# A change to a kernel

A Trainium2 kernel in Tile for eight cores. Each change is traced through the code before it is run; then its result is given, and at the end why.

## The inputs

From the reference program:

~~~python
kernel_name = 'mk_adj_ffn_d2_adj_r2_845830'
~~~

The reference program's inputs, by name, type and shape, before any split over the cores:

~~~text
x: bfloat16 [2048, 256]
adj: bfloat16 [2048, 2048]
L0_gnn_Wgcn1: bfloat16 [256, 256]
L0_gnn_bgcn1: bfloat16 [256]
L0_gnn_Wgcn12: bfloat16 [256, 256]
L0_gnn_bgcn12: bfloat16 [256]
L0_ffn_Wg: bfloat16 [256, 16]
L0_ffn_bg: bfloat16 [16]
L0_ffn_W1: bfloat16 [16, 256, 1024]
L0_ffn_b1: bfloat16 [16, 1024]
L0_ffn_W2: bfloat16 [16, 1024, 256]
L0_ffn_b2: bfloat16 [16, 256]
L0_ffn_gamma: bfloat16 [256]
L0_ffn_beta: bfloat16 [256]
L1_gnn_W: bfloat16 [256, 256]
L1_ffn_Wg: bfloat16 [256, 8]
L1_ffn_W1: bfloat16 [8, 256, 1024]
L1_ffn_b1: bfloat16 [8, 1024]
L1_ffn_W2: bfloat16 [8, 1024, 256]
L1_ffn_b2: bfloat16 [8, 256]
~~~

## The kernel

This version passes the check below.

~~~python
from concourse import bass, mybir
from concourse.masks import make_identity
BF = mybir.dt.bfloat16
F32 = mybir.dt.float32
I32 = mybir.dt.int32
A = mybir.AluOpType
AF = mybir.ActivationFunctionType
ET = mybir.EngineType
G = [list(range(8))]
CORES = ("core_a", "core_b", "hbm")
EPS = 1e-5
LOW, HIGH = -3.0e38, 3.0e38
LAYERS = {
    "L0": (16, 2, [(0, 0, 48), (1, 0, 48), (0, 48, 32), (1, 48, 32)], 80),
    "L1": (8, 1, [(0, 0, 48), (0, 48, 48), (0, 96, 32)], 128),
}
OPTIONAL = {"L0": {2: 0, 3: 1}, "L1": {2: 0}}
def input_shard_spec():
    s2 = (CORES, None)
    return {"x": s2, "adj": s2}
def float_bits(v):
    import struct
    return struct.unpack("<i", struct.pack("<f", v))[0]
def kernel(tc, ins, outs):
    nc = tc.nc
    with (
        tc.sbuf_pool(name="cst", bufs=1) as cst,
        tc.sbuf_pool(name="wk", bufs=2) as wk,
        tc.psum_pool(name="pmm", bufs=7) as pmm,
        tc.psum_pool(name="pwm", bufs=1) as pwm,
        tc.manual_schedule(engines={ET.PE, ET.DVE, ET.Activation, ET.SP}),
    ):
        def mm(shape, dt=F32):
            return pmm.tile(shape, dt, tag="mm", name="mm")
        def sb(shape, dt=F32, name=None):
            return cst.tile(shape, dt, name=name)
        x0 = sb([128, 2, 256], BF, "x0")
        nc.sync.dma_start(out=x0[:], in_=ins["x"].rearrange("(h p) d -> p h d", p=128))
        ad = [sb([128, 2, 512], BF, f"ad{c}") for c in range(4)]
        for c in range(4):
            nc.sync.dma_start(out=ad[c][:], in_=ins["adj"][:, c * 512:(c + 1) * 512].rearrange("(h p) j -> p h j", p=128))
        def wload(name):
            w = sb([128, 2, 256], BF, "w_" + name)
            nc.sync.dma_start(out=w[:], in_=ins[name].rearrange("(k p) d -> p k d", p=128))
            return w
        def bcast(name, n):
            t = sb([128, n], BF, "b_" + name)
            nc.sync.dma_start(out=t[:], in_=ins[name].rearrange("(o n) -> o n", o=1).broadcast_to([128, n]))
            return t
        wg1 = wload("L0_gnn_Wgcn1")
        gb1 = sb([1, 256], BF, "gb1")
        nc.sync.dma_start(out=gb1[:], in_=ins["L0_gnn_bgcn1"].rearrange("(o n) -> o n", o=1))
        wg2 = wload("L0_gnn_Wgcn12")
        gb2 = bcast("L0_gnn_bgcn12", 256)
        wgr = {}
        for L in LAYERS:
            E = LAYERS[L][0]
            wgr[L] = sb([128, 2, E], BF, "wg" + L)
            nc.sync.dma_start(out=wgr[L][:], in_=ins[L + "_ffn_Wg"].rearrange("(k p) e -> p k e", p=128))
        pid = nc.sync.partition_id()
        w1s = {L: sb([128, v[1], 2, 1024], BF, "w1" + L) for L, v in LAYERS.items()}
        w2s = {L: sb([128, v[1], 8, 256], BF, "w2" + L) for L, v in LAYERS.items()}
        def load_w1(L):
            el = LAYERS[L][1]
            for l in range(el):
                nc.sync.dma_start(out=w1s[L][:, l], in_=ins[L + "_ffn_W1"][bass.ds(pid * el + l, 1)].rearrange("e (k p) n -> p (e k) n", p=128))
        def load_w2(L, after):
            el = LAYERS[L][1]
            nc.gpsimd.tensor_copy(w2s[L][0:1, 0, 0, 0:1], after)
            nc.sync.dma_start(out=w2s[L][:], in_=ins[L + "_ffn_W2"][bass.ds(pid * el, el)].rearrange("e (m p) d -> p e m d", p=128))
        load_w1("L0")
        bg = bcast("L0_ffn_bg", 16)
        b1r, b2s = {}, {}
        for L, (E, el, _, _) in LAYERS.items():
            b1r[L] = sb([8 * el, 128], BF, "b1r" + L)
            for l in range(el):
                nc.sync.dma_start(out=b1r[L][8 * l:8 * l + 8, :],
                                  in_=ins[L + "_ffn_b1"][bass.ds(pid * el + l, 1), :].rearrange("e (m p) -> (e m) p", p=128))
            b2s[L] = sb([E, 256], BF, "b2" + L)
            nc.sync.dma_start(out=b2s[L][:], in_=ins[L + "_ffn_b2"][:, :])
        wgl = wload("L1_gnn_W")
        gam = bcast("L0_ffn_gamma", 256)
        bet = bcast("L0_ffn_beta", 256)
        wz = sb([128, 512], BF, "wz")
        nc.vector.memset(wz[:], 1.0)
        ones = wz[:, :128]
        idb = sb([128, 128], BF, "idb")
        make_identity(nc, idb[:])
        mhalf = sb([128, 4], F32, "mhalf")
        nc.vector.memset(mhalf[:], -0.5)
        idf = sb([128, 128], F32, "idf")
        nc.vector.tensor_copy(idf[:], idb[:])
        cmean = sb([128, 128], F32, "cmean")
        nc.vector.memset(cmean[:], 1.0 / 256)
        tri = sb([128, 128], BF, "tri")
        nc.gpsimd.memset(tri[:], 1.0)
        nc.gpsimd.affine_select(out=tri[:], in_=tri[:], compare_op=A.is_ge, fill=0.0, base=0,
                                pattern=[[1, 128]], channel_multiplier=-1)
        lgs = {L: sb([128, 2, v[0] + 6], F32, "lg" + L) for L, v in LAYERS.items()}
        for L in LAYERS:
            nc.vector.memset(lgs[L][:], LOW)
        pw = pwm.tile([128, 512], F32, name="pw")
        def warm(n, cols=512):
            for _ in range(n):
                nc.tensor.matmul(pw[:, :cols], ones, wz[:, :cols], start=True, stop=True)
        def tick(col, n):
            nc.tensor.matmul(pw[0:1, :16], col, idf[:, :16], start=True, stop=True)
            warm(n)
        def rsq(out, in_, n):
            nc.gpsimd.tensor_tensor(out, in_, mhalf[:, :n], A.pow)
        def stats(srcs, epsv, tag):
            st = wk.tile([128, 2, 6], F32, name="st")
            mv = wk.tile([128, 2, 2], F32, name="mv" + tag)
            ve = wk.tile([128, 2], F32, name="ve")
            rs = wk.tile([128, 2], F32, name="rs" + tag)
            for h in range(2):
                nc.vector.bn_stats(st[:, h], srcs[h])
            for h in range(2):
                nc.vector.bn_aggr(mv[:, h], st[:, h])
            if epsv is None:
                nc.vector.tensor_scalar(ve[:], mv[:, :, 1], EPS, None, A.add)
            else:
                nc.vector.tensor_tensor(ve[:], mv[:, :, 1], epsv, A.add)
            rsq(rs[:], ve[:], 2)
            return mv, rs
        def norm(out, src, mv, rs, h):
            nc.vector.tensor_scalar(out, src, mv[:, h, 0:1], rs[:, h:h + 1], A.subtract, A.mult)
        warm(6)
        AT = [sb([128, 2, 256], BF, f"AT{g}") for g in range(8)]
        pd = mm([128, 2])
        def at_group(g, eng):
            pt = mm([128, 2, 256], BF)
            for kk in range(2):
                for h in range(2):
                    o = (g % 2) * 256 + kk * 128
                    nc.tensor.transpose(pt[:, kk, h * 128:(h + 1) * 128], ad[g // 2][:, h, o:o + 128], idb[:])
            if eng == "v":
                nc.vector.tensor_copy(AT[g][:], pt[:])
            else:
                nc.scalar.copy(AT[g][:], pt[:])
        def deg_group(g):
            for h in range(2):
                for kk in range(2):
                    nc.tensor.matmul(pd[:, h:h + 1], AT[g][:, kk, h * 128:(h + 1) * 128], ones[:, 0:1],
                                     start=g == 0 and kk == 0 and h == 0, stop=g == 7 and kk == 1, skip_group_check=True)
        mv, rs = stats([x0[:, 0], x0[:, 1]], None, "a")
        at_group(0, "s")
        at_group(1, "s")
        hx = sb([128, 2, 256], BF, "hx")
        for h in range(2):
            norm(hx[:, h], x0[:, h], mv, rs, h)
        at_group(2, "v")
        at_group(3, "s")
        phx = mm([128, 2, 256], BF)
        for k in range(2):
            for h in range(2):
                nc.tensor.transpose(phx[:, k, h * 128:(h + 1) * 128], hx[:, h, k * 128:(k + 1) * 128], idb[:])
        hxT = sb([128, 2, 256], BF, "hxT")
        nc.vector.tensor_copy(hxT[:], phx[:])
        at_group(4, "v")
        deg_group(0)
        deg_group(1)
        at_group(5, "v")
        deg_group(2)
        deg_group(3)
        at_group(6, "s")
        at_group(7, "v")
        deg_group(4)
        deg_group(5)
        pS = [mm([128, 256]) for h in range(2)]
        for h in range(2):
            for k in range(2):
                nc.tensor.matmul(pS[h][:], hxT[:, k, h * 128:(h + 1) * 128], wg1[:, k], start=k == 0, stop=k == 1)
        deg_group(6)
        deg_group(7)
        degs = sb([128, 2, 2], F32, "degs")
        disb = sb([128, 2, 2], F32, "disb")
        dis, dis1 = disb[:, 0], disb[:, 1]
        nc.vector.tensor_copy(degs[:, 0], pd[:])
        rsq(dis, degs[:, 0], 2)
        nc.vector.tensor_scalar(degs[:, 1], pd[:], 1.0, None, A.add)
        def send_ag(name, parts, sb_out):
            with tc.collective(replica_groups=G, shared_outs=[t[:] for t in sb_out], sems=2) as cc:
                incs = [cc.remote_dma_broadcast_einops(sb_out[h][:], parts[h][:], remote_sem=cc.sems[h],
                                                       repeat="R p d -> S p R d") for h in range(2)]
                for h in range(2):
                    cc.wait_inc(cc.sems[h], incs[h], acquire=[sb_out[h][:]])
        def half_tiles(name, dt=F32):
            return [sb([128, 256], dt, f"{name}{h}") for h in range(2)]
        def ev_tiles(name):
            return [sb([128, 8, 256], BF, f"{name}{h}") for h in range(2)]
        wcs = {}
        for L in LAYERS:
            E = LAYERS[L][0]
            wf = sb([128, 2, E], F32, "wgf" + L)
            nc.scalar.copy(wf[:], wgr[L][:])
            wc = sb([128, 2, E], F32, "wgc" + L)
            pc = mm([128, E])
            for k in range(2):
                nc.tensor.matmul(pc[:], cmean[:], wf[:, k], start=k == 0, stop=k == 1)
            nc.vector.tensor_tensor(wc[:], wf[:], pc[:].unsqueeze(1).broadcast_to([128, 2, E]), A.subtract)
            wcs[L] = wc
        rdeg = sb([128, 2], F32, "rdeg")
        nc.vector.reciprocal(rdeg[:], degs[:, 0])
        s1 = half_tiles("s1", BF)
        nc.vector.tensor_scalar(s1[0][:], pS[0][:], dis[:, 0:1], None, A.mult)
        nc.scalar.activation(s1[1][:], pS[1][:], AF.Copy, scale=dis[:, 1:2])
        ev1 = ev_tiles("ev1")
        send_ag("g1", s1, ev1)
        pwt = mm([128, 2, 256], BF)
        for k in range(2):
            for d in range(2):
                nc.tensor.transpose(pwt[:, d, k * 128:(k + 1) * 128], wg2[:, k, d * 128:(d + 1) * 128], idb[:])
        w12T = sb([128, 2, 256], F32, "w12T")
        nc.scalar.copy(w12T[:], pwt[:])
        warm(2)
        rsq(dis1, degs[:, 1], 2)
        sdeg = sb([128, 2, 2], F32, "sdeg")
        nc.vector.tensor_tensor(sdeg[:, 0], degs[:, 0], dis, A.mult)
        xbs = half_tiles("xbs")
        for h in range(2):
            nc.vector.tensor_tensor(xbs[h][:], x0[:, h], gb2[:], A.add)
            nc.vector.tensor_scalar(xbs[h][:], xbs[h][:], sdeg[:, 0, h:h + 1], None, A.mult)
        pr = mm([1, 256])
        for h in range(2):
            nc.tensor.transpose(pr[:, h * 128:(h + 1) * 128], sdeg[:, 0, h:h + 1], idf[:])
        pwc = mm([128, 2, 16])
        for k in range(2):
            for d in range(2):
                nc.tensor.matmul(pwc[:, k], w12T[:, d, k * 128:(k + 1) * 128], wcs["L0"][:, d], start=d == 0, stop=d == 1)
        sdh = sb([1, 256], BF, "sdh")
        sdl = sb([1, 256], BF, "sdl")
        nc.vector.tensor_copy(sdh[:], pr[:])
        nc.vector.tensor_tensor(sdl[:], pr[:], sdh[:], A.subtract)
        def rows_T(rows):
            pt = [mm([128, 2, 128]) for h in range(2)]
            rT = [wk.tile([128, 2, 128], F32, name=f"rT{h}", bufs=1) for h in range(2)]
            for h in range(2):
                for k in range(2):
                    nc.tensor.transpose(pt[h][:, k], rows[h][:, k * 128:(k + 1) * 128], idf[:])
                nc.scalar.copy(rT[h][:], pt[h][:])
            return rT
        def rows_gate(L, pl, rT):
            for h in range(2):
                for k in range(2):
                    nc.tensor.matmul(pl[:, h], rT[h][:, k], wcs[L][:, k], start=h == 0 and k == 0, stop=False, skip_group_check=True)
        rT = rows_T(xbs)
        wch = sb([128, 2, 16], BF, "wch")
        wcl = sb([128, 2, 16], BF, "wcl")
        nc.vector.tensor_copy(wch[:], pwc[:])
        nc.vector.tensor_tensor(wcl[:], pwc[:], wch[:], A.subtract)
        epd = sb([128, 2, 2], F32, "epd")
        nc.vector.tensor_scalar(epd[:], degs[:], EPS, None, A.mult)
        nc.vector.tensor_tensor(sdeg[:, 1], degs[:, 1], dis1, A.mult)
        pz1 = [mm([128, 256]) for h in range(2)]
        for p in range(2):
            for r in range(8):
                for h in range(2):
                    nc.tensor.matmul(pz1[h][:], AT[r][:, p, h * 128:(h + 1) * 128], ev1[p][:, r],
                                     start=p == 0 and r == 0, stop=p == 1 and r == 7, skip_group_check=True)
            if p == 0:
                for h in range(2):
                    hs = slice(h * 128, (h + 1) * 128)
                    for sd in (sdh, sdl):
                        nc.tensor.matmul(pz1[h][:], sd[:, hs], gb1[:], start=False, stop=False, skip_group_check=True)
        h1 = half_tiles("h1", BF)
        nc.scalar.activation(h1[0][:], pz1[0][:], AF.Relu, scale=rdeg[:, 0:1])
        nc.vector.tensor_scalar(h1[1][:], pz1[1][:], rdeg[:, 1:2], 0.0, A.mult, A.max)
        load_w2("L0", ev1[1][0:1, 0, 0:1])
        ev2 = ev_tiles("ev2")
        send_ag("g2", h1, ev2)
        pz = [mm([128, 256]) for h in range(2)]
        pl = mm([128, 2, 16])
        rows_gate("L0", pl, rT)
        for h in range(2):
            nc.tensor.matmul(pz[h][:], idf[:], xbs[h][:], start=True, stop=False, skip_group_check=True)
        b1s = {}
        for L, (E, el, _, _) in LAYERS.items():
            pt = mm([128, 8 * el], BF)
            nc.tensor.transpose(pt[:], b1r[L][:], idb[:8 * el, :8 * el])
            b1s[L] = sb([128, 8 * el], F32, "b1" + L)
            nc.scalar.copy(b1s[L][:], pt[:])
        iot = {}
        starts = {}
        for v in LAYERS.values():
            for _, c0, cw in v[2]:
                starts[c0] = max(cw, starts.get(c0, 0))
        for c0, cw in starts.items():
            t = sb([128, cw, 8], BF, f"iota{c0}")
            nc.vector.memset(t[0:1, 0, 0:1], 0.0)
            nc.gpsimd.iota(t[:], pattern=[[1, cw], [0, 8]], base=1 + c0, channel_multiplier=0,
                           allow_small_or_imprecise_dtypes=True)
            iot[c0] = t
        slotg = sb([128, 8], F32, "slotg")
        nc.vector.memset(slotg[0:1, 0:1], 0.0)
        nc.gpsimd.iota(slotg[:], pattern=[[16, 8]], base=1, channel_multiplier=1, allow_small_or_imprecise_dtypes=True)
        blk = sb([128, 8], F32, "blk")
        nc.vector.memset(blk[:], -16.0)
        nc.gpsimd.affine_select(out=blk[:], in_=blk[:], compare_op=A.is_ge, fill=0.0, base=-16, pattern=[[-16, 8]],
                                channel_multiplier=1)
        sel = {}
        for L, (E, el, _, _) in LAYERS.items():
            for l in range(el):
                sp = sb([E, 8, 16], BF, f"sp{L}{l}")
                nc.scalar.copy(sp[:], idb[:E, l * 8:l * 8 + 8].unsqueeze(2).broadcast_to([E, 8, 16]))
                sg = sb([E, 8, 16], BF, f"sg{L}{l}")
                nc.scalar.copy(sg[:], idb[:E, :E].rearrange("p (r l) -> p l r", l=el)[:, l].unsqueeze(2).broadcast_to([E, 8, 16]))
                sel[L, l] = sp, sg
        def agg_T(ev, own, hook, fill):
            pa = [mm([128, 256]) for d in range(2)]
            warm(fill)
            aT = [wk.tile([128, 256], BF, name=f"aT{d}") for d in range(2)]
            for p in range(2):
                for dh in range(2):
                    for r in range(8):
                        nc.tensor.matmul(pa[dh][:], ev[p][:, r, dh * 128:(dh + 1) * 128], AT[r][:, p],
                                         start=p == 0 and r == 0, stop=p == 1 and r == 7, skip_group_check=True)
                if p == 0 and own is not None:
                    for dh in range(2):
                        for h in range(2):
                            nc.tensor.matmul(pa[dh][:, h * 128:(h + 1) * 128], own[h][:, dh * 128:(dh + 1) * 128], idb[:],
                                             start=False, stop=False, skip_group_check=True)
                    hook()
            nc.scalar.copy(aT[0][:], pa[0][:])
            nc.vector.tensor_copy(aT[1][:], pa[1][:])
            return aT
        def select(L, hook):
            E, el, units, cap = LAYERS[L]
            lg = lgs[L]
            m8 = wk.tile([128, 2, 8], F32, name="m8")
            mr = wk.tile([128, 2, E + 6], F32, name="mr" + L)
            mask = wk.tile([128, 2, E], BF, name="mask" + L)
            for h in range(2):
                nc.vector.max(m8[:, h], lg[:, h, :E])
            nc.vector.memset(m8[:, :, 2:8], LOW)
            for h in range(2):
                nc.vector.match_replace(mr[:, h], m8[:, h], lg[:, h], HIGH)
            nc.vector.tensor_tensor(mask[:], mr[:, :, :E], lg[:, :, :E], A.not_equal)
            hook(m8)
            pp = mm([128, 2, E])
            nc.tensor.matmul(pp[:, 0], tri[:], mask[:, 0], start=True, stop=True)
            nc.tensor.matmul(pp[:, 1], ones, mask[:, 0], start=True, stop=False)
            nc.tensor.matmul(pp[:, 1], tri[:], mask[:, 1], start=False, stop=True)
            pos = wk.tile([128, 2, el, 8], BF, name="pos" + L)
            nc.vector.tensor_tensor(pos[:], pp[:].rearrange("p h (d l) -> p h l d", l=el),
                                    mask[:].rearrange("p h (d l) -> p h l d", l=el), A.mult)
            return m8, mask, pos, pp
        def dispatch(L, pos, pp, f, mid):
            E, el, units, cap = LAYERS[L]
            nu = len(units)
            Ps, Xr, Xs = [], [], []
            for i, (l, c0, cw) in enumerate(units):
                Ps.append(wk.tile([128, 2, cw, 8], BF, name=f"P{i}", tag=f"P{i}", bufs=1))
                Xs.append(wk.tile([128, 8, 2 * cw + 2], BF, name=f"Xs{i}", tag=f"Xs{i}", bufs=1))
                Xr.append(sb([128, 8, 2 * cw + 2], BF, f"Xr{L}{i}"))
            with tc.collective(replica_groups=G, shared_outs=[t[:] for t in Xr], sems=nu) as cc:
                incs = []
                for i, (l, c0, cw) in enumerate(units):
                    for h in range(2):
                        nc.vector.tensor_tensor(Ps[i][:, h], iot[c0][:, :cw], pos[:, h, l].unsqueeze(1).broadcast_to([128, cw, 8]), A.is_equal)
                    nc.vector.tensor_copy(Xs[i][:, :, 2 * cw:], pp[:, 1].rearrange("p (d l) -> p l d", l=el)[:, l].unsqueeze(2).broadcast_to([128, 8, 2]))
                for i, (l, c0, cw) in enumerate(units):
                    if i == 2:
                        mid()
                    for k in range(2):
                        pxs = mm([128, cw, 8])
                        for h in range(2):
                            nc.tensor.matmul(pxs[:].rearrange("p c d -> p (c d)"), f[h][:, k * 128:(k + 1) * 128],
                                             Ps[i][:, h].rearrange("p c d -> p (c d)"), start=h == 0, stop=h == 1)
                        src = pxs[:].rearrange("p c d -> p d c")
                        dst = Xs[i][:, :, k * cw:(k + 1) * cw]
                        if i > 0 and k == 1:
                            nc.vector.tensor_copy(dst, src)
                        else:
                            nc.scalar.copy(dst, src)
                    incs.append(cc.remote_dma_broadcast_einops(Xr[i][:], Xs[i][:], remote_sem=cc.sems[i], rearrange="R p S f -> S p R f"))
                    if i > 0:
                        cc.wait_inc(cc.sems[i - 1], incs[i - 1], acquire=[Xr[i - 1][:]])
                cc.wait_inc(cc.sems[nu - 1], incs[nu - 1], acquire=[Xr[nu - 1][:]])
            pT = rows16_T(L, [pos[:, h].rearrange("p l d -> p (l d)") for h in range(2)], "pT")
            bp = mm([128, el, 256])
            for l in range(el):
                nc.tensor.matmul(bp[:, l], sel[L, l][0][:].rearrange("p r a -> p (r a)"), pT[:], start=True, stop=True)
            return bp, Xr
        def gate_exp(L, m8, nm, rs):
            E, el, units, cap = LAYERS[L]
            ex = wk.tile([128, 2, E], F32, name="ex" + L)
            sm = wk.tile([128, 2], F32, name="sm")
            for h in range(2):
                nc.scalar.activation(ex[:, h], lgs[L][:, h, :E], AF.Exp, bias=nm[:, h:h + 1],
                                     scale=1.0 if rs is None else rs[:, h:h + 1], accum_out=sm[:, h:h + 1])
            return ex, sm
        def gates(L, mask, ex, sm):
            E, el, units, cap = LAYERS[L]
            gt = wk.tile([128, 2, E], F32, name="gt" + L)
            rsm = wk.tile([128, 2], F32, name="rsm")
            nc.vector.reciprocal(rsm[:], sm[:])
            for h in range(2):
                nc.vector.scalar_tensor_tensor(gt[:, h], ex[:, h], rsm[:, h:h + 1], mask[:, h], A.mult, A.mult)
            gtb = wk.tile([128, 2, E], BF, name="gtb" + L)
            if L == "L1":
                tv = wk.tile([128, 2], F32, name="tv")
                nc.vector.reduce_sum(tv[:], gt[:], axis=mybir.AxisListType.X)
                nc.vector.tensor_scalar(tv[:], tv[:], 1e-6, None, A.add)
                nc.vector.reciprocal(tv[:], tv[:])
                for h in range(2):
                    nc.vector.tensor_scalar(gtb[:, h], gt[:, h], tv[:, h:h + 1], None, A.mult)
            else:
                nc.vector.tensor_copy(gtb[:], gt[:])
            return gtb
        def rows16_T(L, halves, name):
            E = LAYERS[L][0]
            pgt = mm([E, 256], BF)
            for h in range(2):
                nc.tensor.transpose(pgt[:, h * 128:(h + 1) * 128], halves[h], idb[:])
            gT = wk.tile([E, 256], BF, name=name + L)
            nc.scalar.copy(gT[:], pgt[:])
            return gT
        def gated_selection(L, bp, gtb):
            E, el, units, cap = LAYERS[L]
            copy = nc.scalar.copy if L == "L0" else nc.vector.tensor_copy
            ps = wk.tile([128, el, 256], BF, name="ps" + L, bufs=1)
            gs = wk.tile([128, el, 256], BF, name="gs" + L, bufs=1)
            made = []
            def first():
                copy(ps[:], bp[:])
                made.append(rows16_T(L, [gtb[:, h] for h in range(2)], "gT"))
            def second():
                bg = mm([128, el, 256])
                for l in range(el):
                    nc.tensor.matmul(bg[:, l], sel[L, l][1][:].rearrange("p r a -> p (r a)"), made[0][:], start=True, stop=True)
                copy(gs[:], bg[:])
            GTs, parts = [], []
            for i, (l, c0, cw) in enumerate(units):
                nq = cw // 16
                GT = wk.tile([128, nq, 256], BF, name=f"GT{i}", tag=f"GT{i}", bufs=1)
                for q in range(nq):
                    def part(l=l, q=q, g=c0 // 16 + q, GT=GT):
                        nc.vector.scalar_tensor_tensor(GT[:, q], ps[:, l], slotg[:, g:g + 1], gs[:, l], A.is_equal, A.mult)
                    parts.append(part)
                GTs.append(GT)
            return GTs, parts, first, second, made
        def overflow(L, cnt, pos, gtb, f, res, act):
            E, el, units, cap = LAYERS[L]
            n = nc.values_load(cnt[127:128, 0:1].bitcast(I32), min_val=0, max_val=float_bits(512.0))
            with tc.If(n > float_bits(cap + 0.5)):
                with tc.sbuf_pool(name="ov" + L, bufs=1) as ov:
                    over = ov.tile([128, 2, E], F32, name="over", bufs=1)
                    for h in range(2):
                        nc.vector.scalar_tensor_tensor(over[:, h].rearrange("p (d l) -> p l d", l=el), pos[:, h], cap + 0.5,
                                                       gtb[:, h].rearrange("p (d l) -> p l d", l=el), A.is_gt, A.mult)
                    fT = ov.tile([128, 2, 256], BF, name="fT", bufs=1)
                    pwb = pw[:].bitcast(BF)
                    for k in range(2):
                        for h in range(2):
                            o = k * 256 + h * 128
                            nc.tensor.transpose(pwb[:, o:o + 128], f[h][:, k * 128:(k + 1) * 128], idb[:])
                    nc.vector.tensor_copy(fT[:].rearrange("p k t -> p (k t)"), pwb[:, :512])
                    br = ov.tile([8 * E, 128], BF, name="br", bufs=1)
                    nc.sync.dma_start(out=br[:], in_=ins[L + "_ffn_b1"].rearrange("e (m p) -> (e m) p", p=128))
                    nc.tensor.transpose(pwb[:, :8 * E], br[:], idb[:8 * E, :8 * E])
                    ba = ov.tile([128, 8 * E], F32, name="ba", bufs=1)
                    nc.vector.tensor_copy(ba[:], pwb[:, :8 * E])
                    with tc.For_i(0, E, 1) as e:
                        we1 = ov.tile([128, 2, 1024], BF, name="we1")
                        we2 = ov.tile([128, 8, 256], BF, name="we2")
                        nc.sync.dma_start(out=we1[:], in_=ins[L + "_ffn_W1"][bass.ds(e, 1)].rearrange("o (k p) n -> p (o k) n", p=128))
                        nc.sync.dma_start(out=we2[:], in_=ins[L + "_ffn_W2"][bass.ds(e, 1)].rearrange("o (m p) d -> p (o m) d", p=128))
                        ht = ov.tile([128, 8, 256], BF, name="hto")
                        be = ov.tile([128, 8], F32, name="be")
                        oe = ov.tile([128, 2], F32, name="oe")
                        nc.vector.tensor_copy(be[:], ba[:, bass.ds(e * 8, 8)])
                        nc.vector.tensor_copy(oe[:].unsqueeze(2), over[:, :, bass.ds(e, 1)])
                        for m in range(8):
                            for k in range(2):
                                nc.tensor.matmul(pw[:, :256], we1[:, k, m * 128:(m + 1) * 128], fT[:, k], start=k == 0, stop=k == 1)
                            nc.scalar.activation(ht[:, m], pw[:, :256], act, bias=be[:, m:m + 1])
                        for h in range(2):
                            for m in range(8):
                                nc.tensor.matmul(pw[:, :256], ht[:, m, h * 128:(h + 1) * 128], we2[:, m], start=m == 0, stop=m == 7)
                            nc.vector.scalar_tensor_tensor(res[h][:], pw[:, :256], oe[:, h:h + 1], res[h][:], A.mult, A.add)
        def experts(L, Xr, bp, gtb, hi, res, act):
            E, el, units, cap = LAYERS[L]
            w1, w2, b1, b2 = w1s[L], w2s[L], b1s[L], b2s[L]
            GTs, parts, prep1, prep2, made = gated_selection(L, bp, gtb)
            optional = OPTIONAL[L]
            first, last = 0, 1
            nqs = [cw // 16 for _, _, cw in units]
            hts = [wk.tile([128, 8, nq, 8, 16], BF, name=f"ht{i}", tag=f"ht{i}", bufs=1) for i, nq in enumerate(nqs)]
            pieces = [(i, 0, nqs[i]) for i in (first, *optional)] + [(last, 0, 2), (last, 2, 3)]
            Yr = [sb([128, q1 - q0, 256], BF, f"Yr{L}{j}") for j, (i, q0, q1) in enumerate(pieces)]
            Ys = [wk.tile([128, q1 - q0, 256], BF, name=f"Ys{j}", tag=f"Ys{j}", bufs=1) for j, (i, q0, q1) in enumerate(pieces)]
            count = [0]
            rel = [wk.tile([128, 256], BF, name=f"rel{h}", bufs=1) for h in range(2)]
            reh = hi or [wk.tile([128, 256], BF, name=f"reh{h}", bufs=1) for h in range(2)]
            for h in range(2):
                if hi is None:
                    nc.gpsimd.tensor_copy(reh[h][:], res[h][:])
                nc.gpsimd.tensor_tensor(rel[h][:], res[h][:], reh[h][:], A.subtract)
            for j, (i, q0, q1) in enumerate(pieces):
                if i in optional:
                    nc.gpsimd.memset(Ys[j][:], 0.0)
            def ffn1(i, m, q0=0, q1=None):
                l, c0, cw = units[i]
                q1 = nqs[i] if q1 is None else q1
                bb = b1[:, l * 8 + m:l * 8 + m + 1]
                ps = mm([128, q1 - q0, 8, 16])
                for k in range(2):
                    rhs = Xr[i][:, :, k * cw + q0 * 16:k * cw + q1 * 16].rearrange("p s (q a) -> p q s a", a=16)
                    nc.tensor.matmul(ps[:], w1[:, l, k, m * 128:(m + 1) * 128], rhs, start=k == 0, stop=k == 1)
                dst = hts[i][:, m, q0:q1]
                if act == AF.Relu and (m in (2, 5, 7) or i in optional and m % 2):
                    nc.vector.tensor_scalar(dst, ps[:], bb, 0.0, A.add, A.max)
                else:
                    nc.scalar.activation(dst, ps[:], act, bias=bb)
                    if i == last and len(parts) > 4:
                        parts.pop(0)()
            def ffn2(j, q):
                i, q0, q1 = pieces[j]
                l = units[i][0]
                py = mm([128, 256])
                for m in range(8):
                    nc.tensor.matmul(py[:], hts[i][:, m, q].rearrange("p s a -> p (s a)"), w2[:, l, m], start=m == 0, stop=m == 7)
                if count[0] % 2 == 0 or act == AF.Gelu and i == first:
                    nc.vector.tensor_copy(Ys[j][:, q - q0], py[:])
                else:
                    nc.scalar.copy(Ys[j][:, q - q0], py[:])
                count[0] += 1
                if i not in optional and parts and len(parts) <= 4:
                    parts.pop(0)()
            for m in range(8):
                ffn1(first, m)
                if m == 2:
                    prep1()
                if m == 5:
                    prep2()
            most = {}
            for i, j in optional.items():
                cw = units[j][2]
                t = wk.tile([128, 1], F32, name=f"most{i}")
                nc.vector.reduce_max(t[:], Xr[j][:, :, 2 * cw], axis=mybir.AxisListType.X)
                most[i] = t
            for m in range(8):
                ffn1(last, m)
                if act == AF.Gelu and m in (2, 4, 6):
                    ffn2(0, m // 2 - 1)
            for i in optional:
                n = nc.values_load(most[i][127:128, 0:1].bitcast(I32), engines=(ET.PE, ET.DVE, ET.Activation),
                                   min_val=0, max_val=float_bits(512.0))
                (j,) = [j for j in range(len(pieces)) if pieces[j][0] == i]
                def rows16(q):
                    if q == nqs[i]:
                        return
                    with tc.If(n > float_bits(units[i][1] + 16 * q + 0.5)):
                        for m in range(8):
                            ffn1(i, m, q, q + 1)
                        ffn2(j, q)
                        rows16(q + 1)
                rows16(0)
            with tc.collective(replica_groups=G, shared_outs=[t[:] for t in Yr], sems=len(pieces)) as cc:
                incs = {}
                def send(j):
                    incs[j] = cc.remote_dma_broadcast_einops(Yr[j][:], Ys[j][:], remote_sem=cc.sems[j],
                                                             rearrange="R (S a) q d -> S (R a) q d")
                for j in range(1, len(pieces) - 2):
                    send(j)
                if act == AF.Relu:
                    for q in range(3):
                        ffn2(0, q)
                send(0)
                def combine(j):
                    i, q0, q1 = pieces[j]
                    cc.wait_inc(cc.sems[j], incs[j], acquire=[Yr[j][:]])
                    for h in range(2):
                        for q in range(q0, q1):
                            nc.tensor.matmul(po[h][:], GTs[i][:, q, h * 128:(h + 1) * 128], Yr[j][:, q - q0], start=False,
                                             stop=j == len(pieces) - 1 and q == q1 - 1, skip_group_check=True)
                for j in range(len(pieces) - 2, len(pieces)):
                    for q in range(*pieces[j][1:]):
                        ffn2(j, q)
                    send(j)
                while parts:
                    parts.pop(0)()
                po = [mm([128, 256]) for h in range(2)]
                gT = made[0]
                for h in range(2):
                    nc.tensor.matmul(po[h][:], idb[:], reh[h][:], start=True, stop=False, skip_group_check=True)
                    nc.tensor.matmul(po[h][:], idb[:], rel[h][:], start=False, stop=False, skip_group_check=True)
                    nc.tensor.matmul(po[h][:], gT[:, h * 128:(h + 1) * 128], b2[:], start=False, stop=False, skip_group_check=True)
                for j in range(1, len(pieces) - 2):
                    combine(j)
                combine(0)
                combine(len(pieces) - 2)
                combine(len(pieces) - 1)
            return po
        off = sb([128, 1], F32, "off")
        nc.vector.reduce_sum(off[:], blk[:], axis=mybir.AxisListType.X)
        nc.vector.tensor_scalar(slotg[:], slotg[:], off[:], None, A.add)
        aT = agg_T(ev2, None, None, 2)
        for dh in range(2):
            for h in range(2):
                nc.tensor.matmul(pz[h][:], aT[dh][:, h * 128:(h + 1) * 128], wg2[:, dh], start=False, stop=dh == 1,
                                 skip_group_check=True)
        for dh in range(2):
            for h in range(2):
                for w in (wch, wcl):
                    nc.tensor.matmul(pl[:, h], aT[dh][:, h * 128:(h + 1) * 128], w[:, dh], start=False,
                                     stop=dh == 1 and w is wcl, skip_group_check=True)
        warm(6)
        mv, rs = stats([pz[0][:], pz[1][:]], epd[:, 0], "b")
        tick(rs[:, 0:1], 3)
        for h in range(2):
            nc.vector.scalar_tensor_tensor(lgs["L0"][:, h, :16], pl[:, h], rs[:, h:h + 1], bg[:], A.mult, A.add)
        nmr = wk.tile([128, 2], F32, name="nmr")
        f0b = half_tiles("f0b", BF)
        nm = wk.tile([128, 2], F32, name="nm")
        def hook(m8):
            nc.vector.scalar_tensor_tensor(nmr[:], mv[:, :, 0], -1.0, rs[:], A.mult, A.mult)
            nc.vector.tensor_scalar(nm[:], m8[:, :, 0], -1.0, None, A.mult)
        m8, mask, pos, pp = select("L0", hook)
        for h in range(2):
            nc.scalar.activation(f0b[h][:], pz[h][:], AF.Identity, scale=rs[:, h:h + 1], bias=nmr[:, h:h + 1])
        ex, sm = gate_exp("L0", m8, nm, None)
        warm(4)
        cnt = wk.tile([128, 1], F32, name="cnt")
        f0 = half_tiles("f0")
        got = []
        def mid():
            nc.vector.reduce_max(cnt[:], pp[:, 1], axis=mybir.AxisListType.X)
            got.append(gates("L0", mask, ex, sm))
        bp, Xr = dispatch("L0", pos, pp, f0b, mid)
        gtb = got[0]
        for h in range(2):
            nc.scalar.activation(f0[h][:], pz[h][:], AF.Identity, scale=rs[:, h:h + 1], bias=nmr[:, h:h + 1])
        nc.gpsimd.tensor_copy(w1s["L1"][0:1, 0, 0, 0:1], Xr[3][0:1, 0, 0:1])
        load_w1("L1")
        load_w2("L1", Xr[3][0:1, 0, 0:1])
        warm(3)
        overflow("L0", cnt, pos, gtb, f0b, f0, AF.Relu)
        x1b = half_tiles("x1b")
        for h in range(2):
            nc.vector.scalar_tensor_tensor(x1b[h][:], pz[h][:], dis[:, h:h + 1], bet[:], A.mult, A.add)
        po = experts("L0", Xr, bp, gtb, f0b, f0, AF.Relu)
        mvc = wk.tile([128, 2, 2], F32, name="mvc")
        rsc = wk.tile([128, 2], F32, name="rsc")
        vec = wk.tile([128, 2], F32, name="vec")
        st = wk.tile([128, 2, 6], F32, name="st")
        x2 = half_tiles("x2")
        x2t = half_tiles("x2t")
        h2 = half_tiles("h2", BF)
        def half_stats(src, mvx, vex, rsx, h):
            nc.vector.bn_stats(st[:, h], src)
            nc.vector.bn_aggr(mvx[:, h], st[:, h])
            nc.vector.tensor_scalar(vex[:, h:h + 1], mvx[:, h, 1:2], EPS, None, A.add)
            rsq(rsx[:, h:h + 1], vex[:, h:h + 1], 1)
        warm(5)
        for h in range(2):
            half_stats(po[h][:], mvc, vec, rsc, h)
        tick(vec[:, 1:2], 5)
        for h in range(2):
            nc.vector.scalar_tensor_tensor(x2t[h][:], po[h][:], mvc[:, h, 0:1], gam[:], A.subtract, A.mult)
        mvd = wk.tile([128, 2, 2], F32, name="mvd")
        sc = wk.tile([128, 2], F32, name="sc")
        ved = wk.tile([128, 2], F32, name="ved")
        nb = wk.tile([128, 1], F32, name="nb")
        st = wk.tile([128, 2, 6], F32, name="st")
        def x2_half(h):
            nc.vector.scalar_tensor_tensor(x2[h][:], x2t[h][:], rsc[:, h:h + 1], x1b[h][:], A.mult, A.add)
        def x2_stats(h):
            nc.vector.bn_stats(st[:, h], x2[h][:])
            nc.vector.bn_aggr(mvd[:, h], st[:, h])
            nc.vector.tensor_scalar(ved[:, h:h + 1], mvd[:, h, 1:2], EPS, degs[:, 1, h:h + 1], A.add, A.mult)
            rsq(sc[:, h:h + 1], ved[:, h:h + 1], 1)
            tick(ved[:, h:h + 1], 4)
        x2_half(0)
        x2_stats(0)
        x2_half(1)
        nc.vector.scalar_tensor_tensor(nb[:], mvd[:, 0, 0:1], -1.0, sc[:, 0:1], A.mult, A.mult)
        nc.scalar.activation(h2[0][:], x2[0][:], AF.Identity, scale=sc[:, 0:1], bias=nb[:])
        x2_stats(1)
        norm(h2[1][:], x2[1][:], mvd, sc, 1)
        ev3 = ev_tiles("ev3")
        send_ag("g3", h2, ev3)
        x2s = half_tiles("x2s")
        for h in range(2):
            nc.vector.tensor_scalar(x2s[h][:], x2[h][:], sdeg[:, 1, h:h + 1], None, A.mult)
        pl = mm([128, 2, 8])
        rT = rows_T(x2s)
        aT = agg_T(ev3, h2, lambda: rows_gate("L1", pl, rT), 0)
        pzT = [mm([128, 256]) for j in range(2)]
        pz = [mm([128, 256]) for h in range(2)]
        for dh in range(2):
            for j in range(2):
                nc.tensor.matmul(pzT[j][:], wgl[:, dh, j * 128:(j + 1) * 128], aT[dh][:], start=dh == 0, stop=dh == 1)
        for dh in range(2):
            for h in range(2):
                nc.tensor.matmul(pz[h][:], aT[dh][:, h * 128:(h + 1) * 128], wgl[:, dh], start=dh == 0, stop=dh == 1)
        rT = [wk.tile([128, 256], F32, name=f"rTz{j}", bufs=1) for j in range(2)]
        nc.scalar.activation(rT[0][:], pzT[0][:], AF.Relu)
        nc.scalar.activation(rT[1][:], pzT[1][:], AF.Relu)
        for j in range(2):
            for h in range(2):
                nc.tensor.matmul(pl[:, h], rT[j][:, h * 128:(h + 1) * 128], wcs["L1"][:, j], start=False, stop=j == 1,
                                 skip_group_check=True)
        warm(4)
        u3 = half_tiles("u3")
        for h in range(2):
            nc.vector.scalar_tensor_tensor(u3[h][:], pz[h][:], 0.0, x2s[h][:], A.max, A.add)
        mv, rs = stats([u3[0][:], u3[1][:]], epd[:, 1], "e")
        nc.vector.tensor_copy(lgs["L1"][:, :, :8], pl[:])
        f1b = half_tiles("f1b", BF)
        nmr = wk.tile([128, 2], F32, name="nmr")
        nm = wk.tile([128, 2], F32, name="nm")
        def hook(m8):
            nc.vector.scalar_tensor_tensor(nmr[:], mv[:, :, 0], -1.0, rs[:], A.mult, A.mult)
            nc.vector.scalar_tensor_tensor(nm[:], m8[:, :, 0], -1.0, rs[:], A.mult, A.mult)
        m8, mask, pos, pp = select("L1", hook)
        for h in range(2):
            nc.scalar.activation(f1b[h][:], u3[h][:], AF.Identity, scale=rs[:, h:h + 1], bias=nmr[:, h:h + 1])
        ex, sm = gate_exp("L1", m8, nm, rs)
        warm(2)
        cnt = wk.tile([128, 1], F32, name="cnt")
        x3 = half_tiles("x3")
        got = []
        def mid():
            nc.vector.reduce_max(cnt[:], pp[:, 1], axis=mybir.AxisListType.X)
            got.append(gates("L1", mask, ex, sm))
        bp, Xr = dispatch("L1", pos, pp, f1b, mid)
        gtb = got[0]
        for h in range(2):
            nc.scalar.activation(x3[h][:], u3[h][:], AF.Copy, scale=dis1[:, h:h + 1])
        dm = wk.tile([128, 1], F32, name="dm")
        nc.scalar.activation(dm[:], sm[:, 0:1], AF.Gelu)
        warm(8)
        overflow("L1", cnt, pos, gtb, f1b, x3, AF.Gelu)
        po = experts("L1", Xr, bp, gtb, None, x3, AF.Gelu)
        x4 = half_tiles("x4", BF)
        nc.vector.tensor_copy(x4[0][:], po[0][:])
        nc.scalar.copy(x4[1][:], po[1][:])
        fin = ev_tiles("fin")
        send_ag("fin", x4, fin)
        for h in range(2):
            nc.sync.dma_start(out=outs[0].rearrange("(r h p) d -> h p r d", p=128, h=2)[h], in_=fin[h][:])
~~~

## The check

Each version is built for the chip and then run in the instruction-level simulator with its race detector on. The run must end, and the outputs must be finite and agree with the reference within bounds. A version can fail by a data race, a semaphore race, a deadlock, NaN or inf, wrong values, a read of memory that it has not written, or a refusal by the build. The simulator fills memory that was never written with NaN and refuses most reads of bytes that still belong to an earlier tile. Tile gives a tile its slot at its first write; tiles of one tag take their slots in the order in which the code first writes them, while other ready work may be reordered; a deadlock over slots is found when the kernel is built.

## Change 1, to the kernel above

~~~diff
--- before.py
+++ after.py
@@ -479,7 +479,7 @@
                             for m in range(8):
                                 nc.tensor.matmul(pw[:, :256], ht[:, m, h * 128:(h + 1) * 128], we2[:, m], start=m == 0, stop=m == 7)
                             nc.vector.scalar_tensor_tensor(res[h][:], pw[:, :256], oe[:, h:h + 1], res[h][:], A.mult, A.add)
-        def experts(L, Xr, bp, gtb, hi, res, act):
+        def experts(L, Xr, bp, gtb, reh, rel, act):
             E, el, units, cap = LAYERS[L]
             w1, w2, b1, b2 = w1s[L], w2s[L], b1s[L], b2s[L]
             GTs, parts, prep1, prep2, made = gated_selection(L, bp, gtb)
@@ -491,20 +491,14 @@
             Yr = [sb([128, q1 - q0, 256], BF, f"Yr{L}{j}") for j, (i, q0, q1) in enumerate(pieces)]
             Ys = [wk.tile([128, q1 - q0, 256], BF, name=f"Ys{j}", tag=f"Ys{j}", bufs=1) for j, (i, q0, q1) in enumerate(pieces)]
             count = [0]
-            rel = [wk.tile([128, 256], BF, name=f"rel{h}", bufs=1) for h in range(2)]
-            reh = hi or [wk.tile([128, 256], BF, name=f"reh{h}", bufs=1) for h in range(2)]
-            for h in range(2):
-                if hi is None:
-                    nc.gpsimd.tensor_copy(reh[h][:], res[h][:])
-                nc.gpsimd.tensor_tensor(rel[h][:], res[h][:], reh[h][:], A.subtract)
             for j, (i, q0, q1) in enumerate(pieces):
                 if i in optional:
                     nc.gpsimd.memset(Ys[j][:], 0.0)
-            def ffn1(i, m, q0=0, q1=None):
+            def ffn1(i, m, q0=0, q1=None, ps=None):
                 l, c0, cw = units[i]
                 q1 = nqs[i] if q1 is None else q1
                 bb = b1[:, l * 8 + m:l * 8 + m + 1]
-                ps = mm([128, q1 - q0, 8, 16])
+                ps = ps or mm([128, q1 - q0, 8, 16])
                 for k in range(2):
                     rhs = Xr[i][:, :, k * cw + q0 * 16:k * cw + q1 * 16].rearrange("p s (q a) -> p q s a", a=16)
                     nc.tensor.matmul(ps[:], w1[:, l, k, m * 128:(m + 1) * 128], rhs, start=k == 0, stop=k == 1)
@@ -513,12 +507,12 @@
                     nc.vector.tensor_scalar(dst, ps[:], bb, 0.0, A.add, A.max)
                 else:
                     nc.scalar.activation(dst, ps[:], act, bias=bb)
-                    if i == last and len(parts) > 4:
+                    if i == last and m in (0, 1, 3):
                         parts.pop(0)()
-            def ffn2(j, q):
+            def ffn2(j, q, py=None):
                 i, q0, q1 = pieces[j]
                 l = units[i][0]
-                py = mm([128, 256])
+                py = py or mm([128, 256])
                 for m in range(8):
                     nc.tensor.matmul(py[:], hts[i][:, m, q].rearrange("p s a -> p (s a)"), w2[:, l, m], start=m == 0, stop=m == 7)
                 if count[0] % 2 == 0 or act == AF.Gelu and i == first:
@@ -526,7 +520,7 @@
                 else:
                     nc.scalar.copy(Ys[j][:, q - q0], py[:])
                 count[0] += 1
-                if i not in optional and parts and len(parts) <= 4:
+                if i not in optional and parts and act == AF.Relu:
                     parts.pop(0)()
             for m in range(8):
                 ffn1(first, m)
@@ -544,6 +538,14 @@
                 ffn1(last, m)
                 if act == AF.Gelu and m in (2, 4, 6):
                     ffn2(0, m // 2 - 1)
+            po = [mm([128, 256]) for h in range(2)]
+            gT = made[0]
+            for h in range(2):
+                nc.tensor.matmul(po[h][:], idb[:], reh[h][:], start=True, stop=False, skip_group_check=True)
+                nc.tensor.matmul(po[h][:], idb[:], rel[h][:], start=False, stop=False, skip_group_check=True)
+                nc.tensor.matmul(po[h][:], gT[:, h * 128:(h + 1) * 128], b2[:], start=False, stop=False, skip_group_check=True)
+            ob = [mm([128, 4, 8, 16]) for _ in range(2)]
+            oy = mm([128, 256])
             for i in optional:
                 n = nc.values_load(most[i][127:128, 0:1].bitcast(I32), engines=(ET.PE, ET.DVE, ET.Activation),
                                    min_val=0, max_val=float_bits(512.0))
@@ -553,8 +555,8 @@
                         return
                     with tc.If(n > float_bits(units[i][1] + 16 * q + 0.5)):
                         for m in range(8):
-                            ffn1(i, m, q, q + 1)
-                        ffn2(j, q)
+                            ffn1(i, m, q, q + 1, ob[m // 4][:, m % 4:m % 4 + 1])
+                        ffn2(j, q, oy)
                         rows16(q + 1)
                 rows16(0)
             with tc.collective(replica_groups=G, shared_outs=[t[:] for t in Yr], sems=len(pieces)) as cc:
@@ -581,12 +583,6 @@
                     send(j)
                 while parts:
                     parts.pop(0)()
-                po = [mm([128, 256]) for h in range(2)]
-                gT = made[0]
-                for h in range(2):
-                    nc.tensor.matmul(po[h][:], idb[:], reh[h][:], start=True, stop=False, skip_group_check=True)
-                    nc.tensor.matmul(po[h][:], idb[:], rel[h][:], start=False, stop=False, skip_group_check=True)
-                    nc.tensor.matmul(po[h][:], gT[:, h * 128:(h + 1) * 128], b2[:], start=False, stop=False, skip_group_check=True)
                 for j in range(1, len(pieces) - 2):
                     combine(j)
                 combine(0)
@@ -623,7 +619,7 @@
         ex, sm = gate_exp("L0", m8, nm, None)
         warm(4)
         cnt = wk.tile([128, 1], F32, name="cnt")
-        f0 = half_tiles("f0")
+        f0r = half_tiles("f0r", BF)
         got = []
         def mid():
             nc.vector.reduce_max(cnt[:], pp[:, 1], axis=mybir.AxisListType.X)
@@ -631,16 +627,16 @@
         bp, Xr = dispatch("L0", pos, pp, f0b, mid)
         gtb = got[0]
         for h in range(2):
-            nc.scalar.activation(f0[h][:], pz[h][:], AF.Identity, scale=rs[:, h:h + 1], bias=nmr[:, h:h + 1])
+            nc.vector.scalar_tensor_tensor(f0r[h][:], pz[h][:], rs[:, h:h + 1], f0b[h][:], A.mult, A.subtract)
         nc.gpsimd.tensor_copy(w1s["L1"][0:1, 0, 0, 0:1], Xr[3][0:1, 0, 0:1])
         load_w1("L1")
         load_w2("L1", Xr[3][0:1, 0, 0:1])
         warm(3)
-        overflow("L0", cnt, pos, gtb, f0b, f0, AF.Relu)
+        overflow("L0", cnt, pos, gtb, f0b, f0r, AF.Relu)
         x1b = half_tiles("x1b")
         for h in range(2):
             nc.vector.scalar_tensor_tensor(x1b[h][:], pz[h][:], dis[:, h:h + 1], bet[:], A.mult, A.add)
-        po = experts("L0", Xr, bp, gtb, f0b, f0, AF.Relu)
+        po = experts("L0", Xr, bp, gtb, f0b, f0r, AF.Relu)
         mvc = wk.tile([128, 2, 2], F32, name="mvc")
         rsc = wk.tile([128, 2], F32, name="rsc")
         vec = wk.tile([128, 2], F32, name="vec")
@@ -733,7 +729,12 @@
         nc.scalar.activation(dm[:], sm[:, 0:1], AF.Gelu)
         warm(8)
         overflow("L1", cnt, pos, gtb, f1b, x3, AF.Gelu)
-        po = experts("L1", Xr, bp, gtb, None, x3, AF.Gelu)
+        reh = half_tiles("reh", BF)
+        rel = half_tiles("rel", BF)
+        for h in range(2):
+            nc.gpsimd.tensor_copy(reh[h][:], x3[h][:])
+            nc.gpsimd.tensor_tensor(rel[h][:], x3[h][:], reh[h][:], A.subtract)
+        po = experts("L1", Xr, bp, gtb, reh, rel, AF.Gelu)
         x4 = half_tiles("x4", BF)
         nc.vector.tensor_copy(x4[0][:], po[0][:])
         nc.scalar.copy(x4[1][:], po[1][:])
~~~

### Trace

1. Hunks in order.
 - `experts` takes `reh, rel` in place of `hi, res`. The wk tiles `rel*`/`reh*` and their two GpSimd ops go.
 - `ffn1` gains `ps`, `ffn2` gains `py`.
 - Popping of `parts` becomes `m in (0, 1, 3)` in `ffn1` and `act == AF.Relu` in `ffn2`.
 - `po` and its three matmuls per half move ahead of the optional blocks. `ob` (two tiles) and `oy` join tag "mm".
 - The optional `ffn1`/`ffn2` calls write slices of `ob`, and `oy`.
 - `f0` (F32) becomes `f0r` (BF16), computed on VectorE from `pz`, `rs` and `f0b`; `overflow` accumulates into it.
 - For L1, cst tiles `reh0/1`, `rel0/1` are filled before `experts`.

2. Names. Does anything still read `hi`, `res` or `f0`? Inside `experts`, `res` fed only the removed copy and subtract, and `hi` only the removed `reh`. `f0` was read by `overflow` and `experts`, and both calls now get `f0r`. `nmr` is still used for `f0b`. `made[0]` is read after the first loop, where `prep1` appended it at m == 2. Every name has a writer before its read.

3. Space. cst loses 2×1024 bytes (`f0`), gains 2×512 (`f0r`) and 4×512 (`reh`, `rel`); wk loses 4×512. The net is 1024 bytes per partition less. The names "reh0", "rel0", "f0r0" collide with nothing printed.

4. Parts, L0. Widths 48, 48, 32, 32 give 3+3+2+2 = 10 parts. In `ffn1(last, m)` with Relu, m in (2, 5, 7) take VectorE and m = 0, 1, 3 take the scalar branch, so three pop and 7 remain. Then `ffn2(0, 0..2)` pops 3, and the last unit's `ffn2` pops up to 3 more: the last unit is units[1], nq = 3, and `pieces` covers it as (0,2) and (2,3). That leaves 1 for `while parts:`, which runs before the first `combine`. L1: 3+3+2 = 8, three pop, five stay for the `while`. `pop` on an empty list never occurs. The parts read `ps` and `gs`, made at m == 2 and m == 5 of the first unit, before any pop. Counts agree.

5. PSUM slots. The pool has 7. Are there enough with `po` held early? `po` takes 2, `ob` 2, `oy` 1; 2 are left. `ob` is [128,4,8,16] F32: 512 values, 2048 bytes, exactly a bank. Before `po`, the `bp`, `bg`, gate transposes and `ffn1` outputs all have their reader earlier in the code (`copy(ps[:], bp[:])`, `copy(gs[:], bg[:])`, the activations). L0's `pz` is last read by `x1b`, ahead of `experts`. So `po` waits only for reads already issued on ACT and DVE. In the collective each `ffn2` needs one slot, freed by its copy; two suffice even if `ob`/`oy` stayed held, and they are last used in the optional blocks. First-write order is po, ob[0], ob[1], oy, then later `py`, as coded. No slot cycle.

6. First write inside `tc.If`. `ob` and `oy` are declared outside and first written in a conditional block. Could the untaken path lose the release? `hts[2]` has the same form: declared outside, written in `rows16(0)`, again in nested levels, and released afterwards; `Ys[j]` also carries a dependency out of the block to `send(j)`. The bookkeeping of a release across a branch is not printed. Reads of `ob` occur in the same block, right after its writes, so an untaken branch reads nothing unwritten.

7. Bank sharing in `ob`. Four m-values share a bank: PE writes slice m+1 while ACT or DVE reads slice m, which the Trainium skill's PSUM page calls a collision even at disjoint columns. Here the four slices belong to one tile, and Tile serialises same-bank accesses of two engines within a tensor, read against read included. This costs time, not correctness. Flags: each m runs k = 0 (`start`) then k = 1 back to back; the next m's `start` clears the bank's bits but not the finished data. `ob[m // 4][:, m % 4:m % 4 + 1]` is [128,1,8,16], matching `rhs` and `dst` with q1 - q0 = 1. `ps or mm(...)` relies on the truth value of a view or tile; no printed line makes either falsy.

8. `po` accumulation. Each half opens its own bank with `start=True`, then `rel`, then `b2`, and later `combine` with `start=False`. The matmuls issued in between go to other tiles, hence other banks, so no `start` clears `po`'s bits. Nothing between writes that bank.

9. `f0r` value. Old: f0 = pz·rs + nmr, rel = f0 − f0b. New: `pz*rs − f0b`, without `nmr`. Is this wrong? Then f0b + f0r = pz·rs = f0 − nmr, where nmr = −mean·rs is one constant per token row. L0's `po` is read by `half_stats(po[h][:], ...)` and `scalar_tensor_tensor(x2t..., po[h][:], mvc[:, h, 0:1], gam, A.subtract, A.mult)` only. Both remove the row mean, and the variance ignores it. The shift cancels exactly in algebra.

10. Rounding. `f0r` in BF16 now carries mean·rs rather than a residue near 2^-9. With a row mean a small fraction of the deviation, the rounding is about 1e-4, near what the BF16 `Ys` and gates already add to `x2`. L1 routing could be sensitive to it, though not clearly beyond existing noise. `overflow` adding in BF16 matters only above 80 tokens per pair of core and expert, where 256 tokens over 16 experts at two each average 32.

11. Legality. The `f0r` op has one PSUM input, one SBUF input starting at partition 0, an fp32 pointer scalar and an SBUF output. The L1 GpSimd ops touch SBUF only. `x3` after `overflow` feeds `reh`, which feeds `rel`, all tracked by Tile; the same GpSimd pair existed before at the head of `experts`. The ACT activation that wrote `f0` is gone, and DVE's read of `f0b` carries its own tracked dependency.

12. Weighing. No certain fault appears. The riskiest new access is PE writing one slice of `ob` while another is read, closed by the slices sharing one tile whose bank accesses are serialised. The second risk is the dropped `nmr`, closed by the mean subtraction in `x2t`. What remains is rounding and branch-scoped slots. The forecast is a pass.

Verdict before the run: it passes the check (chance of passing: 80 in 100).

### Result

The version passed the check.

## Why change 1 passed

A near version deadlocked:

~~~text
concourse.bass_interp.DeadlockException: Deadlock detected!
Tile Ys1_1580 (needed by I-1583, InstMemset from kernel.py::496) is waiting for a slot of tag 'Ys1' (without tag= or offset=, a tile's tag is its name) of pool 'wk' (bufs=1); all of that tag's slots are held by Ys1_792.
Tile mm_900 (needed by I-899, BassTileConditionalBlock from kernel.py::554) is waiting for a slot of tag 'mm' (without tag= or offset=, a tile's tag is its name) of pool 'pmm' (bufs=7); only 2 of that tag's slots are held (by mm_879, mm_880), but this control-flow block can't start until as many are free as its body uses.
[cut]
~~~

From that version to this one:

~~~diff
--- before.py
+++ after.py
@@ -495,9 +495,9 @@
                 if i in optional:
                     nc.gpsimd.memset(Ys[j][:], 0.0)
-            def ffn1(i, m, q0=0, q1=None):
+            def ffn1(i, m, q0=0, q1=None, ps=None):
                 l, c0, cw = units[i]
                 q1 = nqs[i] if q1 is None else q1
                 bb = b1[:, l * 8 + m:l * 8 + m + 1]
-                ps = mm([128, q1 - q0, 8, 16])
+                ps = ps or mm([128, q1 - q0, 8, 16])
                 for k in range(2):
                     rhs = Xr[i][:, :, k * cw + q0 * 16:k * cw + q1 * 16].rearrange("p s (q a) -> p q s a", a=16)
@@ -510,8 +510,8 @@
                     if i == last and m in (0, 1, 3):
                         parts.pop(0)()
-            def ffn2(j, q):
+            def ffn2(j, q, py=None):
                 i, q0, q1 = pieces[j]
                 l = units[i][0]
-                py = mm([128, 256])
+                py = py or mm([128, 256])
                 for m in range(8):
                     nc.tensor.matmul(py[:], hts[i][:, m, q].rearrange("p s a -> p (s a)"), w2[:, l, m], start=m == 0, stop=m == 7)
@@ -545,4 +545,6 @@
                 nc.tensor.matmul(po[h][:], idb[:], rel[h][:], start=False, stop=False, skip_group_check=True)
                 nc.tensor.matmul(po[h][:], gT[:, h * 128:(h + 1) * 128], b2[:], start=False, stop=False, skip_group_check=True)
+            ob = [mm([128, 4, 8, 16]) for _ in range(2)]
+            oy = mm([128, 256])
             for i in optional:
                 n = nc.values_load(most[i][127:128, 0:1].bitcast(I32), engines=(ET.PE, ET.DVE, ET.Activation),
@@ -554,6 +556,6 @@
                     with tc.If(n > float_bits(units[i][1] + 16 * q + 0.5)):
                         for m in range(8):
-                            ffn1(i, m, q, q + 1)
-                        ffn2(j, q)
+                            ffn1(i, m, q, q + 1, ob[m // 4][:, m % 4:m % 4 + 1])
+                        ffn2(j, q, oy)
                         rows16(q + 1)
                 rows16(0)
~~~

The easiest place to break was PSUM slots once `po` is held across the optional blocks. The near version shows it. It already has `po` early, and its conditional bodies allocate their own tiles: `ps = mm(...)` eight times and `py = mm([128, 256])`, at every nested level. The message states the rule: the block "can't start until as many are free as its body uses", out of `bufs=7`. Only mm_879 and mm_880 were held, likely the two `po` tiles, so five slots were free and the body needed more. The block never starts. `Ys1` waiting on Ys1_792 is likely the consequence: the first layer's piece is never sent, so the second layer's memset gets no slot.

In this version `ob = [mm([128, 4, 8, 16]) for _ in range(2)]` and `oy = mm([128, 256])` are made outside, and the calls `ffn1(i, m, q, q + 1, ob[m // 4][:, m % 4:m % 4 + 1])` and `ffn2(j, q, oy)` pass them in. The whole nest then needs three slots: 2 + 3 = 5 of 7. Each `ob` tile is 4·8·16 = 512 fp32 values, one 2 KiB bank, and the slices of one tile stay serialised between engines by Tile's same-bank tracking.

On a chip. No chip run of this version is shown, and a pass in the simulator leaves that open.

The trace in hindsight. Step 5 decided it: `po` 2, `ob` 2, `oy` 1, two left, which recounts correctly. Its reason is incomplete: it argued from first-write order and ordinary release, and lacked the rule that a conditional block can't start until the slots that its body uses are free or already held by tiles that the body uses. Step 6 came near, asking about release across a branch, but rested on an analogy with `hts[2]`, a tile of another pool.

Step 4: "the last unit's `ffn2` pops up to 3 more" is right; 10 − 3 − 3 − 3 = 1, and 8 − 3 = 5 for the second layer. Step 3's 1024 bytes less recounts.

The pass settles the `ps or mm(...)` doubt and, for this check's inputs, the dropped `nmr` and its BF16 rounding. BF16 accumulation in `overflow` likely stays unexercised.

To carry over. When a PSUM tile is made live across a conditional block, add the tag's slots held outside by tiles that the body does not use to the slots that the block's body uses, nested levels included, and compare the sum with the tag's `bufs`. Slots are not tiles: the first kernel's body makes nine `mm` tiles at each level and still passes with `bufs=7`, while the near version shows that such a body needs more than five slots free.
